# Language adapter with layer norm and shared-plus-expert MLP, batches in pairs

A Trainium2 kernel in raw Bass, and a series of changes to it. Each change is traced through the code, then its result is given.

The kernel takes batches in pairs and loops over `GROUPS` hidden groups, applying to each batch an adapter (up-projection, Relu, down-projection, residual, normalisation) and then an MLP with shared and expert parts. Matrix products run on the tensor queue, most of them from operands split into a rounded `HI` and a remainder `LO`, and the MLP's up-projection is built from sums and differences of blocks. Eight single-bank PSUM tensors, `up_a`, `up_b`, `up_c`, `down[0]` to `down[3]` and `aux`, are shared by all phases, and the first pair has its own prologue that reuses them under `FIRST_BANKS`, `FIRST_B11`, `FIRST_C` and similar lists. Loads and stores are issued from the sync and scalar queues, while the scalar, vector and GpSimd queues do roundings, sums and statistics. Cross-queue order comes from explicit semaphore increments on the producer and a `wait_ge` on the consumer, with a fixed count or one computed per pair.

## The inputs

The reference program's inputs, by name, type and shape:

~~~text
x: float32 [16, 512, 512]
itok_B_0_8: int32 [16]
itok_B_0_7: int32 [16]
L0_cond_W1: float32 [10, 512, 128]
L0_cond_b1: float32 [10, 128]
L0_cond_W2: float32 [10, 128, 512]
L0_cond_b2: float32 [10, 512]
L0_cond_gamma: float32 [10, 512]
L0_cond_beta: float32 [10, 512]
L1_cond_W1: float32 [512, 2048]
L1_cond_b1: float32 [2048]
L1_cond_W2: float32 [2048, 384]
L1_cond_b2: float32 [384]
L1_cond_We: float32 [8, 2048, 128]
L1_cond_be: float32 [8, 128]
~~~

## The kernel

This version passes the check below. Parts that the changes do not touch are left out, as marked.

~~~python
import numpy as np
import concourse.bass as bass
from concourse import mybir
P = 128
class Pair:
    def __init__(self, index):
        self.index = index
    def batch(self, b):
        return self.index * 2 + b
    def count(self, per_pair, extra):
        return self.index * per_pair + extra
    def front(self, per_pair, extra):
        return (self.index - 1) * per_pair + extra
def build(nc, xT, x, lang, expert, a_w1, a_b1, a_w2, a_b2, a_gamma, a_beta,
          m_w1, m_b1, m_w2, m_b2, m_we, m_be, out):
    f32, f32r = mybir.dt.float32, mybir.dt.float32r
    ALU, ACT = mybir.AluOpType, mybir.ActivationFunctionType
    EPS = 1e-5
    BATCHES, TOK, D = x.shape
    HID = m_b1.shape[0] * m_b1.shape[1]
    SHARED, PART = m_w2.shape[1], m_we.shape[-1]
    LANGS, EXPERTS = a_w1.shape[0], m_we.shape[0]
    PAIRS = BATCHES // 2
    KC = D // P
    TT = TOK // P
    HC = HID // P
    GROUPS = HC // 2
    WIDE = PART + SHARED + PART
# ... lines 29 to 43 left out
    HI, LO = 0, 1
# ... lines 45 to 83 left out
    w1_kept = nc.dram_tensor("w1_kept", [GROUPS, P, 2, 7, 2 * P], f32r, kind="Internal").ap()
    w2_kept = nc.dram_tensor("w2_kept", [GROUPS, P, 2, 2, SHARED], f32r, kind="Internal").ap()
    up_a, up_b, up_c = (nc.alloc_psum_tensor(f"up_{n}", [P, TOK], f32) for n in "abc")
    down = [nc.alloc_psum_tensor(f"down{t}", [P, D], f32) for t in range(TT)]
    aux = nc.alloc_psum_tensor("aux", [P, TOK], f32)
    def sem(name):
        return nc.alloc_semaphore(name)
    def sems(name, n):
        return [sem(f"{name}{j}") for j in range(n)]
# ... lines 93 to 95 left out
    in_xT = [sems(f"in_xT{b}_", KC) for b in range(2)]
    in_x = [sems(f"in_x{b}_", TT) for b in range(2)]
    in_aw = [sems(f"in_aw{b}_", 2) for b in range(2)]
    in_b1, in_vec, in_gamma, in_mb = (sems(n, 2) for n in ("in_b1_", "in_vec", "in_gamma", "in_mb"))
    in_const, in_first_aw = sem("in_const"), sem("in_first_aw")
    out_done = [sems(f"out_done{b}_", TT) for b in range(2)]
    pe_p = [None, *sems("pe_p", 8)[1:]]
    pe_h, pe_y = sems("pe_h", 2), sems("pe_y", 2)
    pe_a1, pe_a2 = sem("pe_a1"), sem("pe_a2")
    pe_tr = sems("pe_tr", 2)
    act_s1, act_gelu, act_ghi = sem("act_s1"), sem("act_gelu"), sems("act_ghi", 2)
    act_xhi, act_h0, act_h0hi = sem("act_xhi"), sem("act_h0"), sem("act_h0hi")
    act_b12, act_bhi, act_thi = sem("act_b12"), sem("act_bhi"), sem("act_thi")
    act_w1hi, act_w2hi = sem("act_w1hi"), sem("act_w2hi")
    dve_q, dve_u2, dve_c12, dve_c22, dve_c21 = (sem(n) for n in ("dve_q", "dve_u2", "dve_c12", "dve_c22", "dve_c21"))
    dve_glo = sems("dve_glo", 2)
    dve_xlo, dve_h0lo, b_low, dve_t = (sem(n) for n in ("dve_xlo", "dve_h0lo", "b_low", "dve_t"))
    pool_var = sem("pool_var")
    dve_u, dve_st, dve_mv, dve_var, dve_gm, dve_x1 = (
# ... lines 115 to 129 left out
    def raw(ap):
        return ap.bitcast(f32)
    def xT_tile(m, b, k):
        return (g[:, b, k % 2, k // 2], g_raw[:, b, k % 2, k // 2]) if m is first else (xTs[:, k % 2], xTs_raw[:, k % 2])
    def aw_tile(m, b, n):
        return (xTs[:, n], xTs_raw[:, n]) if m is first and b == 1 else (aw[:, n], aw_raw[:, n])
    def h0_tile(m, b):
        return (bo[:, T4, 1], bo_raw[:, T4, 1]) if m is first and b == 1 else (h0[:, :], h0_raw[:, :])
    def b21_raw(c):
# ... lines 139 to 152 left out
    def nth(i, k, tile):
        order = (C11, C21, C12, C22) if i is first and k == 0 else (C11, C12, C22, C21)
        return order.index(tile) + 1
    def group_done(eng, pr, b, k):
        if k % 2 == 0:
            eng.wait_ge(pe_h[b], pr.count(GROUPS // 2, k // 2 + 1))
        else:
            eng.wait_ge(pe_y[b], pr.count(2 * GROUPS, TT * (k // 2 + 1)))
    def slots_free(eng, i, b, k):
        if k >= 2:
# ... lines 163 to 165 left out
    ADAPTER_UP = {0: (0, 0), 1: (0, 2), 2: (1, 0), 3: (1, 2)}
    ADAPTER_DOWN = {2: (0, 0), 3: (0, 2), 4: (1, 0), 5: (1, 2)}
    ADAPTER_WEIGHTS = {0: (0, 0), 1: (0, 1), 2: (1, 0), 4: (1, 1)}
    FIRST_BANKS = down, (up_b, up_c, aux, down[0])
    FIRST_B11, FIRST_B21 = (down[3], down[1]), (down[2], down[1])
    FIRST_B12, FIRST_B22 = (down[3], up_b), (aux, down[0])
    FIRST_C = up_a, down[2], down[1], up_c
    WARMING = 12, 2, 0, 0
# ... lines 174 to 184 left out
    def b_count(i, of, c):
        order = (B11, B21, B22) if i is first else (B11, B22, B21)
        return i.count(6, order.index(of) * 2 + c + 1)
    def first_hi(eng, tile, of_w, of_x, c, opens):
        s = slice(c * P, (c + 1) * P)
        x_hi = bo[:, of_x, c, HI, :]
        eng.matmul(FIRST_C[tile][:, :], w1[:, 0, HI, of_w, s], x_hi, start=opens, stop=False, skip_group_check=True)
        eng.matmul(FIRST_C[tile][:, :], w1[:, 0, LO, of_w, s], x_hi, start=False, stop=False, skip_group_check=True)
    def first_lo(eng, tile, of_w, of_x, c, closes):
        s = slice(c * P, (c + 1) * P)
        last = eng.matmul(FIRST_C[tile][:, :], w1[:, 0, HI, of_w, s], bo[:, of_x, c, LO, :], start=False,
                          stop=closes, skip_group_check=True)
        if closes:
            last.then_inc(pe_first, 1)
# ... lines 199 to 293 left out
    def pe_p4(eng, i, k):
# ... lines 295 to 297 left out
        up_product(eng, i, up_b, k, A22, T4, False, True).then_inc(pe_p[4], 1)
    def pe_down(eng, pr, b, k, halves=range(2)):
        opens, closes = k % 2 == 0, k % 2 == 1
        if pr is first:
            eng.wait_ge(dve_w2, k + 1)
        else:
            eng.wait_ge(dve_w2, GROUPS)
            eng.wait_ge(in_w2[k % 2], pr.count(8 * GROUPS, 16 * (k // 2 + 1)))
        eng.wait_ge(pool_e[b], pr.count(GROUPS, k + 1))
        cols = slice(b * PART, b * PART + D)
        for h in halves:
            eng.wait_ge(dve_glo[b], pr.count(2 * GROUPS, 2 * k + h + 1))
            for t in range(TT):
                if opens and h == 0:
                    if b == 1:
                        eng.wait_ge(dve_out[0], pr.count(4 * GROUPS, 2 * TT * (k // 2) + 2 * (t + 1)))
                    elif pr is first and k == 0:
                        eng.wait_ge(act_gelu, 4)
                        eng.wait_ge(act_b12, 2)
                        eng.wait_ge(dve_t, 6)
                    else:
                        eng.wait_ge(dve_out[1], pr.count(2 * GROUPS, TT * (k // 2 - 1) + t + 1))
                s = slice(t * P, (t + 1) * P)
                last = three_passes(eng, down[t][:, :], g[:, b, k % 2, h, HI, s], g[:, b, k % 2, h, LO, s],
                                    w2[:, k % 2, h, HI, cols], w2[:, k % 2, h, LO, cols],
                                    opens and h == 0, closes and h == 1)
                if closes and h == 1:
                    last.then_inc(pe_y[b], 1)
        if opens and 1 in halves:
            last.then_inc(pe_h[b], 1)
    def pe_adapter_up(eng, m, b, k, bank=aux):
        if k == 0:
            eng.wait_ge(aw_split, m.front(4, 2 * b + 1))
# ... lines 331 to 335 left out
            else:
                eng.wait_ge(act_h0, m.count(2, 1))
        eng.wait_ge(dve_xlo, m.front(2 * KC, b * KC + k + 1))
        tile, wt = xT_tile(m, b, k)[0], aw_tile(m, b, 0)[0]
        s = slice(k * P, (k + 1) * P)
        three_passes(eng, bank[:, :], wt[:, HI, s], wt[:, LO, s], tile[:, HI, :], tile[:, LO, :],
                     k == 0, k == KC - 1).then_inc(pe_a1, 1)
    def pe_adapter_down(eng, m, b, t, bank):
        if t == 0:
# ... lines 345 to 348 left out
        three_passes(eng, bank[:, :], h[:, HI, s], h[:, LO, s], wt[:, HI, :], wt[:, LO, :],
                     True, True).then_inc(pe_a2, 1)
    def pe_first_up_part(eng, b, bank, k):
        if k == 0:
            eng.wait_ge(in_aw[b][0], 16)
        if b == 0 and k == 2:
            eng.wait_ge(in_first_aw, 16)
        eng.wait_ge(in_xT[b][k], 16)
        eng.matmul(bank[:, :], aw_tile(first, b, 0)[1][:, LO, k * P:(k + 1) * P], xT_tile(first, b, k)[1][:, LO, :],
                   start=k == 0, stop=k == KC - 1, skip_group_check=True).then_inc(pe_a1, 1)
    def pe_first_up(eng, b, bank):
        for k in range(KC):
            pe_first_up_part(eng, b, bank, k)
    def pe_first_x_part(eng, b, t, k):
        bank = FIRST_BANKS[b][t]
        if b == 0:
            eng.wait_ge(in_xT[b][k], 16)
            source = xT_tile(first, b, k)[1][:, LO, :]
        else:
            eng.wait_ge(act_xb, k + 1)
            source = xb_tile(k)
        if b == 1 and k == 0 and t == 2:
            eng.wait_ge(act_h0, 1)
        if b == 1 and k == 0 and t == 3:
            eng.wait_ge(dve_x1, 1)
        last = eng.matmul(bank[:, k * P:(k + 1) * P], source[:, t * P:(t + 1) * P],
                          ident[:, :], is_transpose=True, start=k == 0, stop=k == KC - 1, skip_group_check=True)
        if b == 0 and k == KC - 1:
            last.then_inc(pe_x, 1)
    def pe_first_x(eng, t):
        for k in range(KC):
            pe_first_x_part(eng, 1, t, k)
    def pe_first_b2(eng, t):
        if t == 0:
            eng.wait_ge(act_ones, 1)
            eng.wait_ge(dve_b2lo, 1)
        eng.wait_ge(dve_first_beta, t + 1)
        eng.matmul(FIRST_BANKS[0][t][:, :], ones_row[0:B2_ROWS, :], b2_row[:, HI, :], start=False, stop=False,
                   skip_group_check=True)
    def pe_first_down(eng, b, t):
        s = slice(t * P, (t + 1) * P)
        if t == 0:
            eng.wait_ge(act_h0, b + 1)
            eng.wait_ge(in_aw[b][1], 16)
        eng.matmul(FIRST_BANKS[b][t][:, :], h0_tile(first, b)[1][:, LO, s], aw_tile(first, b, 1)[1][:, LO, :],
                   start=False, stop=True, skip_group_check=True).then_inc(pe_a2, 1)
    def pe_transpose(eng, m, b, c, bank=aux):
        for t in range(TT):
            last = eng.transpose(bank[:, t * P:(t + 1) * P], x1[:, b, t, c * P:(c + 1) * P], ident[:, :])
        last.then_inc(pe_tr[b], 1)
    def pe_first_transpose(eng, of, c, bank):
        for t in range(TT):
            col = (of == B21) * 2 * P + c * P
            last = eng.matmul(bank[:, t * P:(t + 1) * P], x1[:, 0, t, col:col + P], ident[:, :], is_transpose=True,
                              start=t == 0, stop=False, skip_group_check=True)
        last.then_inc(pe_tr[0], 1)
    def pe_first_low(eng, of, c, bank):
        n = b_count(first, of, c)
        eng.wait_ge(act_minus, 1)
        eng.wait_ge(act_kept, n)
        eng.wait_ge(act_bhi, n)
        eng.matmul(bank[:, :], minus[:, :], bo[:, of, c, HI, :], start=False, stop=True,
                   skip_group_check=True).then_inc(pe_lo, 1)
    def pe_first_b12(eng, t):
        eng.wait_ge(dve_x1, TT + t + 1)
        for c in range(2):
            last = eng.transpose(FIRST_B12[c][:, t * P:(t + 1) * P], x1[:, 1, t, c * P:(c + 1) * P], ident[:, :])
            if t == TT - 1:
                last.then_inc(pe_tr[1], 1)
    def pe_first_group(eng, i):
        for c in range(2):
# ... lines 420 to 426 left out
        for c in range(2):
            eng.wait_ge(act_bhi, b_count(i, B22, c))
            first_hi(eng, C12, A12, B22, c, False)
            first_hi(eng, C22, A22, B22, c, False)
        for c in range(2):
            eng.wait_ge(b_low, b_count(i, B22, c))
            first_lo(eng, C12, A12, B22, c, c == 1)
            first_lo(eng, C22, A22, B22, c, c == 1)
    def pe_step(eng, i, m, k):
# ... lines 436 to 446 left out
        if m and k == GROUPS - 1:
            eng.wait_ge(dve_x1, m.count(2 * TT, 2 * TT))
            eng.wait_ge(dve_c21, seven(i, k))
            pe_transpose(eng, m, 1, 0, up_b)
            eng.wait_ge(act_h0, m.count(2, 2))
            pe_transpose(eng, m, 0, 0)
        if k % 2 == 0:
# ... lines 454 to 518 left out
    def act_g(eng, i, k, tile):
        b, h = ((0, 0), (1, 0), (1, 1), (0, 1))[tile]
        if i is first and k == 0:
            eng.wait_ge(pe_first, nth(i, k, tile))
        elif tile == C11:
            eng.wait_ge(pe_p[2], seven(i, k + 1))
        elif tile == C12:
            eng.wait_ge(dve_c12, seven(i, k + 1))
        elif tile == C22:
            eng.wait_ge(dve_c22, seven(i, k + 1))
        else:
            eng.wait_ge(dve_c21, seven(i, k + 1))
        slots_free(eng, i, b, k)
        values = g_raw[:, b, k % 2, h, LO, :]
        source = FIRST_C[tile][:, :] if i is first and k == 0 else (up_a[:, :], u2[:, :], q[:, :], values)[tile]
        j = k + h * GROUPS
        eng.activation(values, source, ACT.Gelu, bias=m_b1_sb[:, j:j + 1]).then_inc(act_gelu, 1)
        if i is not first or k > 0 or tile in (C12, C22):
            act_g_hi(eng, i, k, tile)
    def act_g_hi(eng, i, k, tile):
        b, h = ((0, 0), (1, 0), (1, 1), (0, 1))[tile]
        values = g_raw[:, b, k % 2, h, LO, :]
        eng.wait_ge(act_gelu, i.count(4 * GROUPS, 4 * k + nth(i, k, tile)))
        eng.copy(g[:, b, k % 2, h, HI, :], values).then_inc(act_ghi[b], 1)
    def act_xT_hi(eng, m, b, k):
        tile, values = xT_tile(m, b, k)
        eng.wait_ge(in_xT[b][k], m.count(16, 16))
        eng.copy(tile[:, HI, :], values[:, LO, :]).then_inc(act_xhi, 1)
    def act_relu(eng, m, b, bank=aux):
        tile, values = h0_tile(m, b)
        eng.wait_ge(pe_a1, m.count(2 * KC, (b + 1) * KC))
        eng.wait_ge(in_b1[b], m.count(16, 16))
        if m is not first:
            eng.wait_ge(pe_a2, m.count(2 * TT, b * TT))
            if b == 0:
                eng.wait_ge(dve_t, m.count(8, 0))
                eng.wait_ge(pool_tlo, m.count(8, 0))
        eng.activation(values[:, LO, :], bank[:, :], ACT.Relu, bias=a_b1_sb[:, b:b + 1]).then_inc(act_h0, 1)
        if m is first:
            return
        eng.wait_ge(act_h0, m.count(2, b + 1))
        eng.copy(tile[:, HI, :], values[:, LO, :]).then_inc(act_h0hi, 1)
    def act_aw_hi(eng, m, b, n):
        tile, values = aw_tile(m, b, n)
        eng.wait_ge(in_aw[b][n], m.count(16, 16))
        eng.copy(tile[:, HI, :], values[:, LO, :]).then_inc(aw_rounded, 1)
    def act_first_xb(eng, k):
        eng.wait_ge(in_xT[1][k], 16)
        eng.wait_ge(in_b2[1], 16 * KC)
        eng.activation(xb_tile(k), xT_tile(first, 1, k)[1][:, LO, :], ACT.Identity,
                       bias=b2_column[:, k:k + 1]).then_inc(act_xb, 1)
    def act_first_hi(eng, of, c, bank):
        eng.wait_ge(pe_tr[0], b_count(first, of, c))
        eng.copy(bo[:, of, c, HI, :], bank[:, :]).then_inc(act_bhi, 1)
    def act_first_keep(eng, of, c, bank):
        kept = t1[:, c, :] if of == B11 else b21_raw(c)
        eng.copy(kept, bank[:, :]).then_inc(act_kept, 1)
    def act_first_low(eng, of, c, bank):
        eng.wait_ge(pe_lo, b_count(first, of, c))
        eng.copy(bo[:, of, c, LO, :], bank[:, :]).then_inc(b_low, 1)
    def act_first_b12_hi(eng, c):
        eng.wait_ge(pe_tr[1], c + 1)
        eng.copy(bo[:, B12, c, HI, :], FIRST_B12[c][:, :]).then_inc(act_first_b12, 1)
    def act_first_w_hi(eng, n):
        s = slice(n * A22, n * A22 + 2)
        eng.wait_ge(in_w1raw[0], 48)
        eng.copy(w1[:, 0, HI, s, :], w1_raw[:, 0, LO, s, :]).then_inc(act_first_w, 1)
    def act_b12_copy(eng, m, c, bank=aux):
        eng.wait_ge(pe_tr[1], m.count(KC, c + 1))
        if m is first:
            eng.wait_ge(dve_t, c + 1)
        eng.copy(b12[:, c, :], bank[:, :]).then_inc(act_b12, 1)
    def act_b11_hi(eng, m, c, bank=aux):
        eng.wait_ge(pe_tr[0], m.count(KC, c + 1))
        eng.wait_ge(pe_p[1], seven(m, 0))
        eng.copy(bo[:, B11, c, HI, :], bank[:, :]).then_inc(act_bhi, 1)
    def act_b22_hi(eng, m, c, bank=aux):
        eng.wait_ge(pe_tr[1], m.count(KC, 2 + c + 1))
        eng.wait_ge(pe_p[3], seven(m, 0))
        eng.copy(bo[:, B22, c, HI, :], bank[:, :]).then_inc(act_bhi, 1)
    def act_b21_hi(eng, m, c, bank=aux):
        eng.wait_ge(pe_tr[0], m.count(KC, 2 + c + 1))
        eng.wait_ge(pe_p[2], seven(m, 0))
        eng.copy(bo[:, B21, c, HI, :], bank[:, :]).then_inc(act_bhi, 1)
    def t_order(i):
        if i is first:
            return [(T1, 0), (T1, 1), (T2, 0), (T2, 1), (T3, 0), (T3, 1), (T4, 0), (T4, 1)]
        return [(T1, 0), (T1, 1), (T3, 0), (T2, 0), (T3, 1), (T2, 1), (T4, 0), (T4, 1)]
    T_PRODUCT = {T1: 5, T2: 6, T3: 7, T4: 4}
    def t_values(of, c):
        return {T1: t1[:, c, :], T2: t2_raw(c)}.get(of, bo_raw[:, of, c, LO, :])
    def act_t_hi(eng, m, of, c):
        eng.wait_ge(dve_t, m.count(8, t_order(m).index((of, c)) + 1))
        eng.wait_ge(pe_p[T_PRODUCT[of]], seven(m, 0))
        eng.copy(bo[:, of, c, HI, :], t_values(of, c)).then_inc(act_thi, 1)
    def act_w1_hi(eng, k):
        eng.wait_ge(pool_s, 4 * k)
        eng.copy(w1[:, k % 2, HI, :, :], w1_raw[:, k % 2, LO, :, :]).then_inc(act_w1hi, 1)
# ... lines 617 to 619 left out
    def act_expert_hi(eng, b, k):
        hi, lo, values = expert_tiles(b, k)
        eng.wait_ge(in_e[b][k % 2], 16)
        eng.copy(hi, values).then_inc(act_eh[b], 1)
    def act_second_step(eng, i, m):
        act_first_sum(eng, i, 1)
# ... lines 626 to 706 left out
    def dve_sum_q(eng, i, k):
        eng.wait_ge(pe_p[5], seven(i, k + 1))
        eng.wait_ge(act_s1, seven(i, k + 1))
        if i is not first or k > 1:
            eng.wait_ge(act_gelu, i.count(4 * GROUPS, 4 * (k - 1) + nth(i, k - 1, C22)))
        eng.tensor_tensor(q[:, :], up_c[:, :], s1[:, :], ALU.add).then_inc(dve_q, 1)
    def dve_sum_u2(eng, i, k):
        eng.wait_ge(pe_p[6], seven(i, k + 1))
        if i is first:
            eng.wait_ge(act_s1, seven(i, k + 1))
        if i is not first or k > 1:
            eng.wait_ge(act_gelu, i.count(4 * GROUPS, 4 * (k - 1) + nth(i, k - 1, C12)))
        eng.tensor_tensor(u2[:, :], up_b[:, :], s1[:, :], ALU.add).then_inc(dve_u2, 1)
    def dve_sum_c12(eng, i, k):
        eng.wait_ge(pe_p[3], seven(i, k + 1))
        eng.wait_ge(dve_u2, seven(i, k + 1))
        eng.tensor_tensor(u2[:, :], up_c[:, :], u2[:, :], ALU.add).then_inc(dve_c12, 1)
    def dve_sum_c22(eng, i, k):
        eng.wait_ge(pe_p[7], seven(i, k + 1))
        eng.wait_ge(dve_q, seven(i, k + 1))
        eng.tensor_tensor(q[:, :], up_b[:, :], q[:, :], ALU.add).then_inc(dve_c22, 1)
    def dve_sum_c21(eng, i, k):
        eng.wait_ge(pe_p[4], seven(i, k + 1))
        slots_free(eng, i, 0, k)
        eng.tensor_tensor(g_raw[:, 0, k % 2, 1, LO, :], up_b[:, :], s1[:, :], ALU.add).then_inc(dve_c21, 1)
    def dve_g_lo(eng, i, k, tile):
        b, h = ((0, 0), (1, 0), (1, 1), (0, 1))[tile]
# ... lines 734 to 736 left out
    def dve_down_sum(eng, pr, b, k, tiles=range(TT)):
        for t in tiles:
            eng.wait_ge(pe_y[b], pr.count(2 * GROUPS, TT * (k // 2) + t + 1))
            if k == 1:
                eng.wait_ge(pool_res, pr.count(2 * TT, b * TT + t + 1))
            if b == 0:
                if k > 1:
                    eng.wait_ge(dve_out[0], pr.count(4 * GROUPS, 2 * TT * (k // 2 - 1) + 2 * (t + 1)))
                eng.tensor_tensor(resid[:, 0, t, SHARED:D], down[t][:, 0:PART], resid[:, 0, t, SHARED:D],
                                  ALU.add).then_inc(dve_out[0], 1)
                eng.tensor_tensor(resid[:, 0, t, 0:SHARED], down[t][:, PART:D], resid[:, 0, t, 0:SHARED],
                                  ALU.add).then_inc(dve_out[0], 1)
            else:
                if k > 1:
                    eng.wait_ge(dve_out[1], pr.count(2 * GROUPS, TT * (k // 2 - 1) + t + 1))
                eng.tensor_tensor(resid[:, 1, t, :], down[t][:, :], resid[:, 1, t, :],
                                  ALU.add).then_inc(dve_out[1], 1)
    def dve_xT_lo(eng, m, b, k):
        tile, values = xT_tile(m, b, k)
        eng.wait_ge(act_xhi, m.front(2 * KC, b * KC + k + 1))
        eng.tensor_tensor(tile[:, LO, :], values[:, LO, :], raw(tile[:, HI, :]), ALU.subtract).then_inc(dve_xlo, 1)
    def dve_h0_lo(eng, m, b):
        tile, values = h0_tile(m, b)
        eng.wait_ge(act_h0hi, m.front(2, b + 1))
        eng.tensor_tensor(tile[:, LO, :], values[:, LO, :], raw(tile[:, HI, :]), ALU.subtract).then_inc(dve_h0lo, 1)
    def dve_add_adapter(eng, m, b, t, bank):
        n = b * TT + t + 1
        eng.wait_ge(pe_a2, m.count(2 * TT, n))
        eng.wait_ge(pool_xb, m.front(4 * TT, 2 * n))
        eng.tensor_tensor(x1[:, b, t, :], bank[:, :], x1[:, b, t, :], ALU.add).then_inc(dve_u, 1)
    def dve_moments(eng, m, b, t):
        n = b * TT + t + 1
# ... lines 769 to 773 left out
        eng.wait_ge(dve_mv, m.count(2 * TT, n))
        eng.tensor_scalar(var_eps[:, n - 1:n], mean_var[:, b, t, 1:2], EPS, None, ALU.add).then_inc(dve_var, 1)
        if t == 0:
            eng.wait_ge(in_gamma[b], m.count(16, 16))
# ... lines 778 to 784 left out
    def dve_first_x_beta(eng, t):
# ... lines 786 to 788 left out
        eng.tensor_tensor(x1[:, 0, t, :], FIRST_BANKS[0][t][:, :], vec_tile(first, 0, BETA),
                          ALU.add).then_inc(dve_first_beta, 1)
    def dve_first_moments(eng, b, t, bank):
        n = b * TT + t + 1
# ... lines 793 to 802 left out
    def dve_first_finish(eng, b, t, bank):
# ... lines 804 to 810 left out
        eng.scalar_tensor_tensor(out=x1[:, b, t, :], in0=bank[:, :], scalar=rstd[:, n - 1:n],
                                 in1=x1[:, b, t, :], op0=ALU.mult, op1=ALU.add).then_inc(dve_x1, 1)
    def dve_finish(eng, m, b, t):
        n = b * TT + t + 1
# ... lines 815 to 823 left out
    def dve_b_lo(eng, m, of, c, bank=aux):
        eng.wait_ge(act_bhi, b_count(m, of, c))
        eng.tensor_tensor(bo[:, of, c, LO, :], bank[:, :], raw(bo[:, of, c, HI, :]),
                          ALU.subtract).then_inc(b_low, 1)
# ... lines 828 to 848 left out
    def dve_t3(eng, m, c, bank=aux):
        eng.wait_ge(act_bhi, b_count(m, B22, c))
        if m is first:
            eng.wait_ge(act_b12, c + 1)
        eng.wait_ge(pe_p[7], seven(m, 0))
        eng.tensor_tensor(bo_raw[:, T3, c, LO, :], bank[:, :], b12[:, c, :], ALU.subtract).then_inc(dve_t, 1)
    def dve_t2(eng, m, c, bank=aux):
        eng.wait_ge(act_bhi, b_count(m, B22, c))
        eng.wait_ge(pe_a2, m.count(2 * TT, 2 * TT))
        eng.wait_ge(dve_t, m.count(8, c + 1))
        eng.tensor_tensor(t2_raw(c), bank[:, :], t1[:, c, :], ALU.subtract).then_inc(dve_t, 1)
# ... lines 860 to 867 left out
    def dve_w1_lo(eng, k):
        eng.wait_ge(act_w1hi, k)
        eng.tensor_tensor(w1[:, k % 2, LO, :, :], w1_raw[:, k % 2, LO, :, :], raw(w1[:, k % 2, HI, :, :]),
                          ALU.subtract).then_inc(dve_w1, 1)
    def dve_w2_lo(eng, k):
        eng.wait_ge(act_w2hi, k + 1)
        eng.tensor_tensor(w2[:, k % 2, :, LO, PART:D], w2_raw[:, k % 2, :, LO, PART:D],
                          raw(w2[:, k % 2, :, HI, PART:D]), ALU.subtract).then_inc(dve_w2, 1)
# ... lines 876 to 1064 left out
    def pool_first_x_beta(eng, t):
        eng.wait_ge(in_first_x[t], 16)
        if t == 0:
            eng.wait_ge(in_vec[1], 16)
        eng.tensor_tensor(x1[:, 1, t, :], x1[:, 1, t, :], vec_tile(first, 1, BETA), ALU.add).then_inc(pool_first_beta, 1)
    def pool_first_w1_lo(eng, n):
        if n < 2:
            s = slice(n * A22, n * A22 + 2)
            eng.wait_ge(act_first_w, n + 1)
        else:
            s = slice(A11, A22)
            eng.wait_ge(act_w1hi, GROUPS)
        eng.tensor_tensor(w1[:, 0, LO, s, :], w1_raw[:, 0, LO, s, :], raw(w1[:, 0, HI, s, :]),
                          ALU.subtract).then_inc(pool_w1, 1)
    def pool_rsqrt(eng, m, b, t):
        n = b * TT + t + 1
        if m is first:
            eng.wait_ge(dve_mv, n)
            eng.tensor_scalar(var_eps[:, n - 1:n], mean_var[:, b, t, 1:2], EPS, None, ALU.add).then_inc(pool_var, 1)
            eng.wait_ge(pool_var, n)
        else:
            eng.wait_ge(dve_var, m.front(2 * TT, n))
        eng.tensor_tensor(rstd[:, n - 1:n], var_eps[:, n - 1:n], minus_half[:, :], ALU.pow).then_inc(pool_rstd, 1)
# ... lines 1088 to 1112 left out
    def pool_weight_sums(eng, k, parts=range(4)):
        w = w1_raw[:, k % 2, LO]
        eng.wait_ge(in_w1raw[k % 2], 48 * (k // 2 + 1))
        if 0 in parts:
            eng.tensor_tensor(w[:, S1, :], a21[:, k % 2, :], w[:, A22, :], ALU.add).then_inc(pool_s, 1)
        if 1 in parts:
            eng.tensor_tensor(w[:, S3, :], w[:, A11, :], a21[:, k % 2, :], ALU.subtract).then_inc(pool_s, 1)
        if 2 in parts:
            eng.wait_ge(pool_s, 4 * k - 3)
            eng.tensor_tensor(w[:, S2, :], w[:, S1, :], w[:, A11, :], ALU.subtract).then_inc(pool_s, 1)
        if 3 in parts:
            eng.wait_ge(pool_s, 4 * k - 1)
            eng.tensor_tensor(w[:, S4, :], w[:, A12, :], w[:, S2, :], ALU.subtract).then_inc(pool_s, 1)
# ... lines 1126 to 1230 left out
    def load_aw(eng, m, b, n, language):
        if m is not first:
            if n == 0:
                eng.wait_ge(pe_a1, m.count(2 * KC, b * KC))
            else:
                eng.wait_ge(pe_a2, m.count(2 * TT, b * TT))
        src = a_w1 if n == 0 else a_w2
        eng.dma_start(aw_tile(m, b, n)[1][:, LO, :], src[language, :, :]).then_inc(in_aw[b][n], 16)
# ... lines 1239 to 1242 left out
    def load_b1(eng, m, b, language):
        if m is not first:
            eng.wait_ge(act_h0, m.count(2, b - 1))
        eng.dma_start(a_b1_sb[:, b:b + 1], a_b1[language, :, :]).then_inc(in_b1[b], 16)
# ... lines 1247 to 1257 left out
    def load_b2_column(eng, language):
        for k in range(KC):
            eng.dma_start(b2_column[:, k:k + 1], a_b2_columns[language, k, :, :]).then_inc(in_b2[1], 16)
# ... lines 1261 to 1263 left out
    def load_first_beta(eng, b, language):
        eng.dma_start(vec_tile(first, b, BETA), a_beta[language, :, :].to_broadcast([P, D])).then_inc(in_vec[b], 16)
    def load_gamma(eng, m, b, language):
        if m is not first:
            eng.wait_ge(dve_gm, m.count(2 * TT, b * TT))
        eng.dma_start(vec_tile(m, b, GAMMA), a_gamma[language, :, :].to_broadcast([P, D])).then_inc(in_gamma[b], 16)
    def load_x(eng, m, b, ts=range(TT)):
        for t in ts:
            if m is not first:
                eng.wait_ge(dve_x1, m.count(2 * TT, (b - 1) * TT + t + 1))
            eng.dma_start(xs[:, t, :], x[m.batch(b), t * P:(t + 1) * P, :]).then_inc(in_x[b][t], 16)
    def load_expert_bias(eng, m, b, expert_id):
        eng.wait_ge(pool_res, m.count(2 * TT, 0))
# ... lines 1277 to 1280 left out
    def load_w1_raw(eng, k):
# ... lines 1282 to 1286 left out
        w, of = w1_raw[:, k % 2, LO], k % GROUPS
        eng.dma_start(w[:, A11:A12 + 1, :], m_w1[of, :, :].rearrange("p (a n) -> p a n", a=2)).then_inc(in_w1raw[k % 2], 16)
        to = w[:, A21, :] if k == 0 else a21[:, k % 2, :]
        eng.dma_start(to, m_w1[of + GROUPS, :, 0:2 * P]).then_inc(in_w1raw[k % 2], 16)
# ... lines 1291 to 1310 left out
        eng.wait_ge(kept_w2[k % 2], 8 * GROUPS)
        slots_free(eng, i, 0, k)
        slots_free(eng, i, 1, k)
        eng.dma_start(raw(w2[:, k % 2, :, :, PART:D]), raw(w2_kept[k, :, :, :, :])).then_inc(in_w2[k % 2], 16)
    def load_experts(eng, k, experts):
        for b in range(2):
            cols = slice(0, PART) if b == 0 else slice(D, WIDE)
            eng.dma_start(w2_raw[:, k % 2, :, LO, cols],
                          m_we_groups[experts[b], k // 2, k % 2, :, :, :]).then_inc(in_e[b][k % 2], 16)
    def store(eng, i, b):
        for t in range(TT):
            if b == 0:
                eng.wait_ge(dve_out[0], i.count(4 * GROUPS, 3 * GROUPS + 2 * (t + 1)))
            else:
                eng.wait_ge(dve_out[1], i.count(2 * GROUPS, 3 * GROUPS // 2 + t + 1))
            eng.dma_start(out[i.batch(b), t * P:(t + 1) * P, :], resid[:, b, t, :]).then_inc(out_done[b][t], 16)
    def language_of(eng, m, b):
        return eng.value_load(lang[0:1, m.batch(b):m.batch(b) + 1], min_val=0, max_val=LANGS - 1)
    def expert_ids(eng, i):
        return [eng.value_load(expert[0:1, i.batch(b):i.batch(b) + 1], min_val=0, max_val=EXPERTS - 1) for b in range(2)]
    def sp_early(eng, m, language):
# ... lines 1332 to 1334 left out
    def sp_pair(eng, i, m, after, ids):
# ... lines 1336 to 1340 left out
        for k in range(GROUPS):
            if i is first:
                if k == 0:
                    eng.wait_ge(pe_a1, 2 * KC)
                    eng.wait_ge(pe_a2, 2 * TT)
                    sp_early(eng, m, language_a)
# ... lines 1347 to 1411 left out
    def run(eng, step):
        for n, i in enumerate(pairs):
            for k in range(GROUPS):
                step(eng, i, pairs[n + 1] if n + 1 < PAIRS else None, k)
    with nc.Block() as block:
        @block.sync
        def _(eng):
            language = language_of(eng, first, 0)
            load_first_aw(eng, language)
            load_first_beta(eng, 0, language)
            load_first_b2(eng, language)
            load_b1(eng, first, 0, language)
            load_aw(eng, first, 0, 1, language)
            load_gamma(eng, first, 0, language)
            for k in range(KC):
                load_xT(eng, first, 1, k)
            load_w1_raw(eng, 0)
            eng.dma_start(m_b1_sb[:, :], m_b1).then_inc(in_const, 16)
            load_w1_raw(eng, 1)
            load_first_x(eng)
            load_w2_raw(eng, 0)
            experts = expert_ids(eng, first)
            load_experts(eng, 0, experts)
            load_w2_raw(eng, 1)
            load_experts(eng, 1, experts)
            for b in range(2):
                eng.dma_start(m_bias[:, b, 0:SHARED], m_b2.to_broadcast([P, SHARED])).then_inc(in_mb[b], 16)
                load_expert_bias(eng, first, b, experts[b])
            ids = experts, language_of(eng, pairs[1], 0)
            for n, i in enumerate(pairs):
                ids = sp_pair(eng, i, pairs[n + 1] if n + 1 < PAIRS else None,
                              pairs[n + 2] if n + 2 < PAIRS else None, ids)
            for b in range(2):
                store(eng, last_pair, b)
            for b in range(2):
                for t in range(TT):
                    eng.wait_ge(out_done[b][t], 16 * PAIRS)
        @block.tensor
        def _(eng):
            eng.wait_ge(pool_ident, 1)
            for k in range(KC):
                for _ in range(WARMING[k]):
                    eng.transpose(up_c[:, 0:P], ident[:, :], ident[:, :])
                for t in range(TT):
                    pe_first_x_part(eng, 0, t, k)
            pe_first_up(eng, 0, aux)
            pe_first_b2(eng, 0)
            pe_first_b2(eng, 1)
            for t in range(TT):
                pe_first_down(eng, 0, t)
                if t + 2 < TT:
                    pe_first_b2(eng, t + 2)
            pe_first_up(eng, 1, up_a)
            pe_first_x(eng, 0)
            pe_first_x(eng, 1)
            pe_first_down(eng, 1, 0)
            pe_first_down(eng, 1, 1)
            pe_first_x(eng, 2)
            pe_first_x(eng, 3)
            eng.wait_ge(dve_x1, TT)
            for c in range(2):
                pe_first_transpose(eng, B11, c, FIRST_B11[c])
# ... lines 1474 to 1476 left out
            eng.wait_ge(pool_w1, 2)
            for c in range(2):
                eng.wait_ge(act_bhi, b_count(first, B11, c))
                first_hi(eng, C11, A11, B11, c, c == 0)
            for c in range(2):
                pe_first_low(eng, B11, c, FIRST_B11[c])
            eng.wait_ge(act_bhi, b_count(first, B21, 0))
            first_hi(eng, C11, A12, B21, 0, False)
            pe_first_low(eng, B21, 0, FIRST_B21[0])
            eng.wait_ge(dve_x1, TT + 2)
            first_hi(eng, C21, A21, B11, 0, True)
            eng.wait_ge(b_low, 2)
            pe_first_transpose(eng, B21, 1, FIRST_B21[1])
            for c in range(2):
                first_lo(eng, C11, A11, B11, c, False)
            pe_first_b12(eng, 0)
            pe_first_b12(eng, 1)
            first_hi(eng, C21, A21, B11, 1, False)
            pe_first_low(eng, B21, 1, FIRST_B21[1])
            for c in range(2):
                first_lo(eng, C21, A21, B11, c, False)
            eng.wait_ge(act_bhi, b_count(first, B21, 1))
            first_hi(eng, C11, A12, B21, 1, False)
            pe_first_b12(eng, 2)
            pe_first_b12(eng, 3)
            for c in range(2):
                pe_transpose(eng, first, 1, 2 + c, FIRST_B22[c])
            eng.wait_ge(b_low, 4)
            for c in range(2):
                first_lo(eng, C11, A12, B21, c, c == 1)
            first_half(eng, C21, A22, B21, False, True)
            run(eng, pe_step)
            pe_down(eng, last_pair, 0, GROUPS - 1)
            pe_down(eng, last_pair, 1, GROUPS - 2)
            pe_down(eng, last_pair, 1, GROUPS - 1)
        @block.scalar
        def _(eng):
            for k in range(KC):
                load_xT(eng, first, 0, k)
            eng.wait_ge(pool_c, 4)
            eng.activation(act_spare[:, :], minus_half[:, :], ACT.Gelu).then_inc(act_ready, 1)
            eng.copy(ones_row[:, :], ones_row_raw[:, :]).then_inc(act_ones, 1)
            language = language_of(eng, first, 1)
            load_aw(eng, first, 1, 0, language)
            load_b2_column(eng, language)
            load_b1(eng, first, 1, language)
            act_relu(eng, first, 0)
            load_aw(eng, first, 1, 1, language)
            load_first_beta(eng, 1, language)
            load_gamma(eng, first, 1, language)
            eng.wait_ge(pool_minus, 1)
            eng.copy(minus[:, :], minus_raw[:, :]).then_inc(act_minus, 1)
            for k in range(KC):
                act_first_xb(eng, k)
            act_first_w_hi(eng, 0)
            act_first_w_hi(eng, 1)
            act_relu(eng, first, 1, up_a)
            act_w2_hi(eng, 0)
            for c in range(2):
                act_first_hi(eng, B11, c, FIRST_B11[c])
            for c in range(2):
                act_first_keep(eng, B11, c, FIRST_B11[c])
            act_first_hi(eng, B21, 0, FIRST_B21[0])
            act_first_keep(eng, B21, 0, FIRST_B21[0])
            for c in range(2):
                act_first_low(eng, B11, c, FIRST_B11[c])
            act_w2_hi(eng, 1)
            act_first_hi(eng, B21, 1, FIRST_B21[1])
            act_first_keep(eng, B21, 1, FIRST_B21[1])
            for c in range(2):
                act_first_low(eng, B21, c, FIRST_B21[c])
            act_first_b12_hi(eng, 0)
            act_first_b12_hi(eng, 1)
            act_b22_hi(eng, first, 0, FIRST_B22[0])
            act_b22_hi(eng, first, 1, FIRST_B22[1])
            for c in range(2):
                act_t_hi(eng, first, T1, c)
                act_b12_copy(eng, first, c, FIRST_B12[c])
            act_w1_hi(eng, 1)
            for c in range(2):
                act_t_hi(eng, first, T2, c)
            eng.wait_ge(in_const, 16)
            act_g(eng, first, 0, C11)
            act_g(eng, first, 0, C21)
            for c in range(2):
                act_xT_hi(eng, pairs[1], 0, c)
            act_aw_hi(eng, pairs[1], 0, 0)
            for c in range(2):
                act_t_hi(eng, first, T3, c)
            run(eng, act_step)
            act_g(eng, last_pair, GROUPS - 1, C21)
        @block.vector
        def _(eng):
            for t in range(TT):
                dve_first_x_beta(eng, t)
                if t == 0:
                    dve_b2_lo(eng)
            for t in range(TT):
                dve_first_moments(eng, 0, t, FIRST_BANKS[0][t])
                if t > 0:
                    dve_first_finish(eng, 0, t - 1, FIRST_BANKS[0][t - 1])
            dve_first_finish(eng, 0, 3, FIRST_BANKS[0][3])
            for t in range(TT):
                dve_first_moments(eng, 1, t, FIRST_BANKS[1][t])
                if t > 0:
                    dve_first_finish(eng, 1, t - 1, FIRST_BANKS[1][t - 1])
            dve_first_finish(eng, 1, 3, FIRST_BANKS[1][3])
            dve_w2_lo(eng, 0)
            for c in range(2):
                dve_first_b12_lo(eng, c)
                dve_first_t1(eng, c)
            for c in range(2):
                dve_t2(eng, first, c, FIRST_B22[c])
            for c in range(2):
                dve_b_lo(eng, first, B22, c, FIRST_B22[c])
            dve_w1_lo(eng, 1)
            for c in range(2):
                dve_t3(eng, first, c, FIRST_B22[c])
            for c in range(2):
                dve_xT_lo(eng, pairs[1], 0, c)
            dve_w2_lo(eng, 1)
            run(eng, dve_step)
            dve_sum_c21(eng, last_pair, GROUPS - 1)
            dve_g_lo(eng, last_pair, GROUPS - 1, C21)
            dve_down_sum(eng, last_pair, 0, GROUPS - 1)
            dve_down_sum(eng, last_pair, 1, GROUPS - 1)
        @block.gpsimd
        def _(eng):
            eng.memset(minus_half[:, :], -0.5).then_inc(pool_c, 1)
            eng.memset(ident[:, :], 0.0).then_inc(pool_c, 1)
            eng.memset(ones[:, :, :], 1.0).then_inc(pool_c, 1)
            eng.memset(ones_row_raw[:, :], 1.0).then_inc(pool_c, 1)
            eng.wait_ge(pool_c, 4)
            eng.affine_select(out=ident[:, :], in_=ident[:, :], compare_op=ALU.not_equal, fill=1.0,
                              base=0, pattern=[[-1, P]], channel_multiplier=1).then_inc(pool_ident, 1)
            eng.memset(b2_row_raw[:, LO, :], 0.0).then_inc(pool_c, 1)
            eng.memset(minus_raw[:, :], 0.0).then_inc(pool_c, 1)
            eng.wait_ge(pool_c, 6)
            eng.affine_select(out=minus_raw[:, :], in_=minus_raw[:, :], compare_op=ALU.not_equal, fill=-1.0,
                              base=0, pattern=[[-1, P]], channel_multiplier=1).then_inc(pool_minus, 1)
            pool_b2_hi(eng)
            pool_rsqrt(eng, first, 0, 0)
            pool_rsqrt(eng, first, 0, 1)
            pool_rsqrt(eng, first, 0, 2)
            pool_first_w1_lo(eng, 0)
            pool_rsqrt(eng, first, 0, 3)
            pool_first_w1_lo(eng, 1)
            for t in range(TT):
                pool_first_x_beta(eng, t)
                if t == 2:
                    pool_weight_sums(eng, 1, (0,))
                pool_rsqrt(eng, first, 1, t)
            pool_weight_sums(eng, 1, (1, 2, 3))
            pool_expert(eng, first, 0, 0)
            run(eng, pool_step)
def kernel(x, itok_B_0_8, itok_B_0_7, L0_cond_W1, L0_cond_b1, L0_cond_W2, L0_cond_b2,
           L0_cond_gamma, L0_cond_beta, L1_cond_W1, L1_cond_b1, L1_cond_W2, L1_cond_b2,
           L1_cond_We, L1_cond_be):
    import concourse.bacc as bacc
    from concourse.bass_utils import run_bass_kernel_spmd
    B, S, D = x.shape
    L, _, A = L0_cond_W1.shape
    HID = L1_cond_W1.shape[1]
    E, _, PART = L1_cond_We.shape
    KC, HC = D // P, HID // P
# ... lines 1642 to 1661 left out
    args = [nc.dram_tensor(n, a.shape, mybir.dt.from_np(a.dtype), kind="ExternalInput").ap()
            for n, a in arrays.items()]
    out = nc.dram_tensor("out", (B, S, D), mybir.dt.float32, kind="ExternalOutput").ap()
# ... lines 1665 to 1667 left out
~~~

## The check

Each version is built for the chip and then run in the instruction-level simulator with its race detector on. The run must end, and the outputs must be finite and agree with the reference within bounds. A version can fail by a data race (a PSUM bank conflict among them), a semaphore race, a deadlock, NaN or inf, wrong values, a read of memory that it has not written, or a refusal by the build. The simulator fills memory that was never written with NaN and refuses most reads of bytes that still belong to an earlier tile.

## Change 1, to the kernel above

~~~diff
--- before.py
+++ after.py
@@ -1495,12 +1495,11 @@
             pe_first_low(eng, B21, 1, FIRST_B21[1])
             for c in range(2):
                 first_lo(eng, C21, A21, B11, c, False)
-            eng.wait_ge(act_bhi, b_count(first, B21, 1))
-            first_hi(eng, C11, A12, B21, 1, False)
             pe_first_b12(eng, 2)
             pe_first_b12(eng, 3)
             for c in range(2):
                 pe_transpose(eng, first, 1, 2 + c, FIRST_B22[c])
+            first_hi(eng, C11, A12, B21, 1, False)
             eng.wait_ge(b_low, 4)
             for c in range(2):
                 first_lo(eng, C11, A12, B21, c, c == 1)
@@ -1552,9 +1551,9 @@
             for c in range(2):
                 act_t_hi(eng, first, T1, c)
                 act_b12_copy(eng, first, c, FIRST_B12[c])
+            for c in range(2):
+                act_t_hi(eng, first, T2, c)
             act_w1_hi(eng, 1)
-            for c in range(2):
-                act_t_hi(eng, first, T2, c)
             eng.wait_ge(in_const, 16)
             act_g(eng, first, 0, C11)
             act_g(eng, first, 0, C21)
@@ -1589,9 +1588,9 @@
                 dve_t2(eng, first, c, FIRST_B22[c])
             for c in range(2):
                 dve_b_lo(eng, first, B22, c, FIRST_B22[c])
+            for c in range(2):
+                dve_t3(eng, first, c, FIRST_B22[c])
             dve_w1_lo(eng, 1)
-            for c in range(2):
-                dve_t3(eng, first, c, FIRST_B22[c])
             for c in range(2):
                 dve_xT_lo(eng, pairs[1], 0, c)
             dve_w2_lo(eng, 1)
~~~

The change moves the tensor queue's `first_hi` of `C11` with `B21` column 1 behind the `FIRST_B22` transposes without its own `act_bhi` wait, and puts the `T2` roundings and `dve_t3` ahead of `act_w1_hi` and `dve_w1_lo`. Two things are to be checked: whether `bo[:, B21, 1, HI, :]` is complete before that matmul reads it, and whether the reordered scalar and vector queues wait on each other without a cycle.

`act_first_hi` for `B21` column 1 writes `bo[:, B21, 1, HI, :]` and gives the fourth `act_bhi` increment, after two for `B11` and one for `B21` column 0. `pe_first_low(eng, B21, 1, FIRST_B21[1])` stands earlier in the tensor queue and waits for `act_bhi` at `b_count(first, B21, 1)` = 1 * 2 + 1 + 1 = 4, the value the deleted wait asked for. The steps now in front of the matmul write `down[3]`, `up_b`, `aux` and `down[0]`; `C11` accumulates in `up_a`. The operand is complete and the sum undisturbed.

The scalar queue runs `T1` with `act_b12_copy`, then `T2`, then `act_w1_hi(eng, 1)`. The vector queue runs `dve_t2`, `dve_b_lo`, `dve_t3`, `dve_w1_lo(eng, 1)`. `T2` waits for `dve_t` 3 and 4, raised by `dve_t2`. `dve_t3` waits for `act_b12` 1 and 2, raised before `T2`. `dve_w1_lo` waits for `act_w1hi` 1, whose producer needs `pool_s` 4, raised by the four parts of `pool_weight_sums(eng, 1, ...)`. Each of these waits is met by a step issued earlier than anything that depends on the waiter, so they close no circle.

Verdict: it passes the check.

Result: the version passed the check.

## Change 2, to the kernel above

~~~diff
--- before.py
+++ after.py
@@ -102,6 +102,7 @@
     pe_p = [None, *sems("pe_p", 8)[1:]]
     pe_h, pe_y = sems("pe_h", 2), sems("pe_y", 2)
     pe_a1, pe_a2 = sem("pe_a1"), sem("pe_a2")
+    pe_first_half, act_first_half = sem("pe_first_half"), sem("act_first_half")
     pe_tr = sems("pe_tr", 2)
     act_s1, act_gelu, act_ghi = sem("act_s1"), sem("act_gelu"), sems("act_ghi", 2)
     act_xhi, act_h0, act_h0hi = sem("act_xhi"), sem("act_h0"), sem("act_h0hi")
@@ -359,6 +360,24 @@
     def pe_first_up(eng, b, bank):
         for k in range(KC):
             pe_first_up_part(eng, b, bank, k)
+    def pe_first_up_halves(eng):
+        half = TOK // 2
+        for n in range(2):
+            for k in range(KC):
+                if n == 0 and k == 0:
+                    eng.wait_ge(in_aw[0][0], 16)
+                if n == 0 and k == 2:
+                    eng.wait_ge(in_first_aw, 16)
+                if n == 0:
+                    eng.wait_ge(in_xT[0][k], 16)
+                s = slice(n * half, (n + 1) * half)
+                last = eng.matmul(aux[:, s], aw_tile(first, 0, 0)[1][:, LO, k * P:(k + 1) * P],
+                                  xT_tile(first, 0, k)[1][:, LO, s], start=k == 0, stop=k == KC - 1,
+                                  skip_group_check=True)
+                if n == 1:
+                    last.then_inc(pe_a1, 1)
+                elif k == KC - 1:
+                    last.then_inc(pe_first_half, 1)
     def pe_first_x_part(eng, b, t, k):
         bank = FIRST_BANKS[b][t]
         if b == 0:
@@ -388,8 +407,11 @@
     def pe_first_down(eng, b, t):
         s = slice(t * P, (t + 1) * P)
         if t == 0:
+            eng.wait_ge(in_aw[b][1], 16)
+        if b == 0 and t == 0:
+            eng.wait_ge(act_first_half, 1)
+        elif t == 2 * (1 - b):
             eng.wait_ge(act_h0, b + 1)
-            eng.wait_ge(in_aw[b][1], 16)
         eng.matmul(FIRST_BANKS[b][t][:, :], h0_tile(first, b)[1][:, LO, s], aw_tile(first, b, 1)[1][:, LO, :],
                    start=False, stop=True, skip_group_check=True).then_inc(pe_a2, 1)
     def pe_transpose(eng, m, b, c, bank=aux):
@@ -558,6 +580,15 @@
             return
         eng.wait_ge(act_h0, m.count(2, b + 1))
         eng.copy(tile[:, HI, :], values[:, LO, :]).then_inc(act_h0hi, 1)
+    def act_first_relu(eng):
+        values, half = h0_tile(first, 0)[1], TOK // 2
+        eng.wait_ge(in_b1[0], 16)
+        eng.wait_ge(pe_first_half, 1)
+        eng.activation(values[:, LO, 0:half], aux[:, 0:half], ACT.Relu,
+                       bias=a_b1_sb[:, 0:1]).then_inc(act_first_half, 1)
+        eng.wait_ge(pe_a1, KC)
+        eng.activation(values[:, LO, half:TOK], aux[:, half:TOK], ACT.Relu,
+                       bias=a_b1_sb[:, 0:1]).then_inc(act_h0, 1)
     def act_aw_hi(eng, m, b, n):
         tile, values = aw_tile(m, b, n)
         eng.wait_ge(in_aw[b][n], m.count(16, 16))
@@ -746,6 +777,11 @@
                                   ALU.add).then_inc(dve_out[0], 1)
                 eng.tensor_tensor(resid[:, 0, t, 0:SHARED], down[t][:, PART:D], resid[:, 0, t, 0:SHARED],
                                   ALU.add).then_inc(dve_out[0], 1)
+            elif pr is last_pair and k == GROUPS - 1 and t == TT - 1:
+                eng.wait_ge(dve_out[1], pr.count(2 * GROUPS, TT * (k // 2 - 1) + t + 1))
+                for s in (slice(0, D // 2), slice(D // 2, D)):
+                    eng.tensor_tensor(resid[:, 1, t, s], down[t][:, s], resid[:, 1, t, s],
+                                      ALU.add).then_inc(dve_out[1], 1)
             else:
                 if k > 1:
                     eng.wait_ge(dve_out[1], pr.count(2 * GROUPS, TT * (k // 2 - 1) + t + 1))
@@ -1317,8 +1353,15 @@
             cols = slice(0, PART) if b == 0 else slice(D, WIDE)
             eng.dma_start(w2_raw[:, k % 2, :, LO, cols],
                           m_we_groups[experts[b], k // 2, k % 2, :, :, :]).then_inc(in_e[b][k % 2], 16)
+    def store_last_tile(eng, n):
+        s, t = slice(n * D // 2, (n + 1) * D // 2), TT - 1
+        eng.wait_ge(dve_out[1], last_pair.count(2 * GROUPS, 2 * GROUPS + n))
+        eng.dma_start(out[last_pair.batch(1), t * P:(t + 1) * P, s], resid[:, 1, t, s]).then_inc(out_done[1][t], 16)
     def store(eng, i, b):
         for t in range(TT):
+            if i is last_pair and b == 1 and t == TT - 1:
+                store_last_tile(eng, 1)
+                return
             if b == 0:
                 eng.wait_ge(dve_out[0], i.count(4 * GROUPS, 3 * GROUPS + 2 * (t + 1)))
             else:
@@ -1445,7 +1488,7 @@
                 store(eng, last_pair, b)
             for b in range(2):
                 for t in range(TT):
-                    eng.wait_ge(out_done[b][t], 16 * PAIRS)
+                    eng.wait_ge(out_done[b][t], 16 * PAIRS + (16 if (b, t) == (1, TT - 1) else 0))
         @block.tensor
         def _(eng):
             eng.wait_ge(pool_ident, 1)
@@ -1454,13 +1497,12 @@
                     eng.transpose(up_c[:, 0:P], ident[:, :], ident[:, :])
                 for t in range(TT):
                     pe_first_x_part(eng, 0, t, k)
-            pe_first_up(eng, 0, aux)
-            pe_first_b2(eng, 0)
-            pe_first_b2(eng, 1)
-            for t in range(TT):
-                pe_first_down(eng, 0, t)
-                if t + 2 < TT:
-                    pe_first_b2(eng, t + 2)
+            pe_first_up_halves(eng)
+            for n in (0, 2):
+                pe_first_b2(eng, n)
+                pe_first_b2(eng, n + 1)
+                pe_first_down(eng, 0, n)
+                pe_first_down(eng, 0, n + 1)
             pe_first_up(eng, 1, up_a)
             pe_first_x(eng, 0)
             pe_first_x(eng, 1)
@@ -1520,7 +1562,7 @@
             load_aw(eng, first, 1, 0, language)
             load_b2_column(eng, language)
             load_b1(eng, first, 1, language)
-            act_relu(eng, first, 0)
+            act_first_relu(eng)
             load_aw(eng, first, 1, 1, language)
             load_first_beta(eng, 1, language)
             load_gamma(eng, first, 1, language)
@@ -1565,6 +1607,7 @@
                 act_t_hi(eng, first, T3, c)
             run(eng, act_step)
             act_g(eng, last_pair, GROUPS - 1, C21)
+            store_last_tile(eng, 0)
         @block.vector
         def _(eng):
             for t in range(TT):
~~~

The change computes the first adapter up-projection in two token halves of `aux`, each with its own Relu, and splits the last output tile's sum and store into column halves, with the two stores issued from two queues. Two things are to be checked: whether tensor writes and scalar reads of bank `aux` never overlap in time, and whether `dve_out[1]` and `out_done[1][TT - 1]` count each half exactly.

`aux` is `[P, TOK]` in float32, and with `TT` of 4 that is 512 columns, 2048 bytes, one PSUM bank on all 128 partitions. `pe_first_up_halves` issues four matmuls into `aux[:, 0:256]` and then four into `aux[:, 256:512]`. Its input waits are all under `n == 0`, so the second four follow directly. The fourth matmul raises `pe_first_half`, and `act_first_relu` reads `aux[:, 0:half]` after `eng.wait_ge(pe_first_half, 1)`.

That wait orders the read behind matmuls one to four only. Matmuls five to eight write the same bank while the Relu reads it, and the `pe_a1` wait comes after that read. The Trainium skill's PSUM page says that two engines on one bank and quadrant collide even on disjoint columns, and that the colliding read mostly gets wrong data. This is a real race on the chip.

The counts at the other place agree. The last tile's halves bring `dve_out[1]` to `2 * GROUPS` and `2 * GROUPS + 1` within the pair, as `store_last_tile` expects, and its two stores give `out_done[1][TT - 1]` the extra 16.

Verdict: it fails with a data race.

Result: the version failed with a data race.

~~~text
PsumBankConflict: PSUM bank conflict (core 0): Activation READ(aux) and the earlier PE WRITE(aux) both use PSUM bank 7, partitions 0-31, and nothing orders them: the earlier instruction is PE instruction #38 and engine Activation is only synchronized with PE instructions through #34. Two engines may not access one 2048-byte PSUM bank within the same 32-partition quadrant at the same time, reads included and whether or not their bytes overlap (here partitions 0-127 on PE and 0-127 on Activation): the bank is one single-ported RAM per partition and the hardware does not arbitrate. On trn2 the NEFF runs to completion and NRT reports TRAINIUM_NC_ERROR_TYPE_PSUM_COLLISION (NRT_EXEC_COMPLETED_WITH_ERR, code 1004), a colliding read can return corrupted data and a colliding Activation or DVE write is mostly dropped; measured for every pairing of a PE write, an Activation read or write and a DVE read or write in one block, clean across quadrants and across banks. Order the two with a semaphore wait, or put them on different banks. (neuron-cc's scheduler fences such pairs, in a pass concourse does not run; Tile serializes the accesses to each PSUM bank.)
[cut]
~~~

## Change 3, to the kernel above

~~~diff
--- before.py
+++ after.py
@@ -1454,7 +1454,10 @@
                     eng.transpose(up_c[:, 0:P], ident[:, :], ident[:, :])
                 for t in range(TT):
                     pe_first_x_part(eng, 0, t, k)
-            pe_first_up(eng, 0, aux)
+                if k == 2:
+                    pe_first_up_part(eng, 0, aux, 0)
+            for k in range(1, KC):
+                pe_first_up_part(eng, 0, aux, k)
             pe_first_b2(eng, 0)
             pe_first_b2(eng, 1)
             for t in range(TT):
@@ -1483,15 +1486,14 @@
             eng.wait_ge(act_bhi, b_count(first, B21, 0))
             first_hi(eng, C11, A12, B21, 0, False)
             pe_first_low(eng, B21, 0, FIRST_B21[0])
-            eng.wait_ge(dve_x1, TT + 2)
-            first_hi(eng, C21, A21, B11, 0, True)
             eng.wait_ge(b_low, 2)
             pe_first_transpose(eng, B21, 1, FIRST_B21[1])
             for c in range(2):
                 first_lo(eng, C11, A11, B11, c, False)
             pe_first_b12(eng, 0)
             pe_first_b12(eng, 1)
-            first_hi(eng, C21, A21, B11, 1, False)
+            for c in range(2):
+                first_hi(eng, C21, A21, B11, c, c == 0)
             pe_first_low(eng, B21, 1, FIRST_B21[1])
             for c in range(2):
                 first_lo(eng, C21, A21, B11, c, False)
~~~

The change issues the first `aux` up-projection matmul before the last group of batch-0 transposes, and moves `C21`'s first `first_hi` behind `pe_first_b12(eng, 1)`, removing the explicit `dve_x1` wait. Two things are to be checked: whether `dve_first_finish` has read `up_c` before `C21` opens there, and whether the early matmul finds its operands loaded and `aux` undisturbed until the accumulation ends.

`FIRST_C[C21]` is `up_c`, which is also `FIRST_BANKS[1][1]`, the bank `dve_first_finish` reads for batch 1, tile 1. That instruction itself raises `dve_x1`; four increments come from batch 0, so it is number 6, `TT + 2`. `pe_first_b12(eng, 1)` waits for `TT + t + 1` = 6, and both `C21` calls now follow it on the tensor queue. The steps that lost the earlier wait write `down[1]`, `up_a`, `down[3]` and `up_b`. `up_b`'s reader is covered by the wait for 5 in `pe_first_b12(eng, 0)`, and `down[1]` and `down[3]` by `b_low` 2. `c == 0` still opens the group once.

`pe_first_up_part(eng, 0, aux, 0)` carries its own waits for `in_aw[0][0]` and `in_xT[0][0]`, so its operands are loaded wherever it is issued. The four transposes that follow write `FIRST_BANKS[0]`, which is `down`, and `WARMING[3]` is 0. The open sum in `aux` is left alone until parts 1 to 3 add to it with `start` false. `pe_a1` still reaches `KC` only after all four, and `act_relu` waits for that count.

Verdict: it passes the check.

Result: the version passed the check.

## Change 4, to the kernel above

This one passes the check and is taken as given; later changes start from it.

~~~diff
--- before.py
+++ after.py
@@ -102,6 +102,7 @@
     pe_p = [None, *sems("pe_p", 8)[1:]]
     pe_h, pe_y = sems("pe_h", 2), sems("pe_y", 2)
     pe_a1, pe_a2 = sem("pe_a1"), sem("pe_a2")
+    pe_first_half, act_first_half = sem("pe_first_half"), sem("act_first_half")
     pe_tr = sems("pe_tr", 2)
     act_s1, act_gelu, act_ghi = sem("act_s1"), sem("act_gelu"), sems("act_ghi", 2)
     act_xhi, act_h0, act_h0hi = sem("act_xhi"), sem("act_h0"), sem("act_h0hi")
@@ -359,6 +360,24 @@
     def pe_first_up(eng, b, bank):
         for k in range(KC):
             pe_first_up_part(eng, b, bank, k)
+    def pe_first_up_halves(eng):
+        half = TOK // 2
+        for n in range(2):
+            for k in range(KC):
+                if n == 0 and k == 0:
+                    eng.wait_ge(in_aw[0][0], 16)
+                if n == 0 and k == 2:
+                    eng.wait_ge(in_first_aw, 16)
+                if n == 0:
+                    eng.wait_ge(in_xT[0][k], 16)
+                s = slice(n * half, (n + 1) * half)
+                last = eng.matmul((up_b, aux)[n][:, s], aw_tile(first, 0, 0)[1][:, LO, k * P:(k + 1) * P],
+                                  xT_tile(first, 0, k)[1][:, LO, s], start=k == 0, stop=k == KC - 1,
+                                  skip_group_check=True)
+                if n == 1:
+                    last.then_inc(pe_a1, 1)
+                elif k == KC - 1:
+                    last.then_inc(pe_first_half, 1)
     def pe_first_x_part(eng, b, t, k):
         bank = FIRST_BANKS[b][t]
         if b == 0:
@@ -388,8 +407,11 @@
     def pe_first_down(eng, b, t):
         s = slice(t * P, (t + 1) * P)
         if t == 0:
+            eng.wait_ge(in_aw[b][1], 16)
+        if b == 0 and t == 0:
+            eng.wait_ge(act_first_half, 1)
+        elif t == 2 * (1 - b):
             eng.wait_ge(act_h0, b + 1)
-            eng.wait_ge(in_aw[b][1], 16)
         eng.matmul(FIRST_BANKS[b][t][:, :], h0_tile(first, b)[1][:, LO, s], aw_tile(first, b, 1)[1][:, LO, :],
                    start=False, stop=True, skip_group_check=True).then_inc(pe_a2, 1)
     def pe_transpose(eng, m, b, c, bank=aux):
@@ -558,6 +580,15 @@
             return
         eng.wait_ge(act_h0, m.count(2, b + 1))
         eng.copy(tile[:, HI, :], values[:, LO, :]).then_inc(act_h0hi, 1)
+    def act_first_relu(eng):
+        values, half = h0_tile(first, 0)[1], TOK // 2
+        eng.wait_ge(in_b1[0], 16)
+        eng.wait_ge(pe_first_half, 1)
+        eng.activation(values[:, LO, 0:half], up_b[:, 0:half], ACT.Relu,
+                       bias=a_b1_sb[:, 0:1]).then_inc(act_first_half, 1)
+        eng.wait_ge(pe_a1, KC)
+        eng.activation(values[:, LO, half:TOK], aux[:, half:TOK], ACT.Relu,
+                       bias=a_b1_sb[:, 0:1]).then_inc(act_h0, 1)
     def act_aw_hi(eng, m, b, n):
         tile, values = aw_tile(m, b, n)
         eng.wait_ge(in_aw[b][n], m.count(16, 16))
@@ -746,6 +777,11 @@
                                   ALU.add).then_inc(dve_out[0], 1)
                 eng.tensor_tensor(resid[:, 0, t, 0:SHARED], down[t][:, PART:D], resid[:, 0, t, 0:SHARED],
                                   ALU.add).then_inc(dve_out[0], 1)
+            elif pr is last_pair and k == GROUPS - 1 and t == TT - 1:
+                eng.wait_ge(dve_out[1], pr.count(2 * GROUPS, TT * (k // 2 - 1) + t + 1))
+                for s in (slice(0, D // 2), slice(D // 2, D)):
+                    eng.tensor_tensor(resid[:, 1, t, s], down[t][:, s], resid[:, 1, t, s],
+                                      ALU.add).then_inc(dve_out[1], 1)
             else:
                 if k > 1:
                     eng.wait_ge(dve_out[1], pr.count(2 * GROUPS, TT * (k // 2 - 1) + t + 1))
@@ -1317,8 +1353,15 @@
             cols = slice(0, PART) if b == 0 else slice(D, WIDE)
             eng.dma_start(w2_raw[:, k % 2, :, LO, cols],
                           m_we_groups[experts[b], k // 2, k % 2, :, :, :]).then_inc(in_e[b][k % 2], 16)
+    def store_last_tile(eng, n):
+        s, t = slice(n * D // 2, (n + 1) * D // 2), TT - 1
+        eng.wait_ge(dve_out[1], last_pair.count(2 * GROUPS, 2 * GROUPS + n))
+        eng.dma_start(out[last_pair.batch(1), t * P:(t + 1) * P, s], resid[:, 1, t, s]).then_inc(out_done[1][t], 16)
     def store(eng, i, b):
         for t in range(TT):
+            if i is last_pair and b == 1 and t == TT - 1:
+                store_last_tile(eng, 1)
+                return
             if b == 0:
                 eng.wait_ge(dve_out[0], i.count(4 * GROUPS, 3 * GROUPS + 2 * (t + 1)))
             else:
@@ -1445,7 +1488,7 @@
                 store(eng, last_pair, b)
             for b in range(2):
                 for t in range(TT):
-                    eng.wait_ge(out_done[b][t], 16 * PAIRS)
+                    eng.wait_ge(out_done[b][t], 16 * PAIRS + (16 if (b, t) == (1, TT - 1) else 0))
         @block.tensor
         def _(eng):
             eng.wait_ge(pool_ident, 1)
@@ -1454,13 +1497,12 @@
                     eng.transpose(up_c[:, 0:P], ident[:, :], ident[:, :])
                 for t in range(TT):
                     pe_first_x_part(eng, 0, t, k)
-            pe_first_up(eng, 0, aux)
-            pe_first_b2(eng, 0)
-            pe_first_b2(eng, 1)
-            for t in range(TT):
-                pe_first_down(eng, 0, t)
-                if t + 2 < TT:
-                    pe_first_b2(eng, t + 2)
+            pe_first_up_halves(eng)
+            for n in (0, 2):
+                pe_first_b2(eng, n)
+                pe_first_b2(eng, n + 1)
+                pe_first_down(eng, 0, n)
+                pe_first_down(eng, 0, n + 1)
             pe_first_up(eng, 1, up_a)
             pe_first_x(eng, 0)
             pe_first_x(eng, 1)
@@ -1520,7 +1562,7 @@
             load_aw(eng, first, 1, 0, language)
             load_b2_column(eng, language)
             load_b1(eng, first, 1, language)
-            act_relu(eng, first, 0)
+            act_first_relu(eng)
             load_aw(eng, first, 1, 1, language)
             load_first_beta(eng, 1, language)
             load_gamma(eng, first, 1, language)
@@ -1565,6 +1607,7 @@
                 act_t_hi(eng, first, T3, c)
             run(eng, act_step)
             act_g(eng, last_pair, GROUPS - 1, C21)
+            store_last_tile(eng, 0)
         @block.vector
         def _(eng):
             for t in range(TT):
@@ -1623,10 +1666,8 @@
             pool_first_w1_lo(eng, 1)
             for t in range(TT):
                 pool_first_x_beta(eng, t)
-                if t == 2:
-                    pool_weight_sums(eng, 1, (0,))
                 pool_rsqrt(eng, first, 1, t)
-            pool_weight_sums(eng, 1, (1, 2, 3))
+            pool_weight_sums(eng, 1)
             pool_expert(eng, first, 0, 0)
             run(eng, pool_step)
 def kernel(x, itok_B_0_8, itok_B_0_7, L0_cond_W1, L0_cond_b1, L0_cond_W2, L0_cond_b2,
~~~

## Change 5, on top of change 4

~~~diff
--- before.py
+++ after.py
@@ -1525,24 +1525,22 @@
             eng.wait_ge(act_bhi, b_count(first, B21, 0))
             first_hi(eng, C11, A12, B21, 0, False)
             pe_first_low(eng, B21, 0, FIRST_B21[0])
-            eng.wait_ge(dve_x1, TT + 2)
-            first_hi(eng, C21, A21, B11, 0, True)
             eng.wait_ge(b_low, 2)
             pe_first_transpose(eng, B21, 1, FIRST_B21[1])
             for c in range(2):
                 first_lo(eng, C11, A11, B11, c, False)
             pe_first_b12(eng, 0)
             pe_first_b12(eng, 1)
-            first_hi(eng, C21, A21, B11, 1, False)
+            for c in range(2):
+                first_hi(eng, C21, A21, B11, c, c == 0)
             pe_first_low(eng, B21, 1, FIRST_B21[1])
             for c in range(2):
                 first_lo(eng, C21, A21, B11, c, False)
-            eng.wait_ge(act_bhi, b_count(first, B21, 1))
-            first_hi(eng, C11, A12, B21, 1, False)
             pe_first_b12(eng, 2)
             pe_first_b12(eng, 3)
             for c in range(2):
                 pe_transpose(eng, first, 1, 2 + c, FIRST_B22[c])
+            first_hi(eng, C11, A12, B21, 1, False)
             eng.wait_ge(b_low, 4)
             for c in range(2):
                 first_lo(eng, C11, A12, B21, c, c == 1)
~~~

The change moves the `first_hi` call for `C21` on `B11` column 0 behind `pe_first_b12(eng, 1)`, where the one on column 1 already stood, moves the `C11` call on `B21` column 1 behind the `FIRST_B22` transposes, and removes their explicit waits. Two things are to be checked: whether `act_first_hi` has written `bo[:, B21, 1, HI, :]` before `C11` reads it, and whether `dve_first_finish` has finished with `up_c` before `C21` opens there.

`bo[:, B21, 1, HI, :]` is written by `act_first_hi(eng, B21, 1, FIRST_B21[1])`, the fourth scalar copy to raise `act_bhi`. On the tensor queue `pe_first_low(eng, B21, 1, FIRST_B21[1])` computes `n` as `b_count(first, B21, 1)` = 4 and waits for `act_bhi` 4, since its own matmul reads the same operand. The moved `C11` call comes later on that queue, behind `pe_first_b12` and the `FIRST_B22` transposes, whose banks are `down[3]`, `up_b`, `aux` and `down[0]`. `C11` keeps `up_a`, and its closing `first_lo` still follows.

`C21` accumulates in `up_c`, the bank of batch 1, tile 1 in `FIRST_BANKS`. The `dve_first_finish` that reads it raises `dve_x1` from 5 to 6, after four increments for batch 0 and one for tile 0. `pe_first_b12(eng, 1)` waits for `TT + 2` = 6 and now stands directly before both `C21` calls, so the deleted wait had the same value. The steps between write `down[1]`, `up_a`, `down[3]` and `up_b`; `b_low` 2 covers the readers of `down[1]` and `down[3]`, and the wait for 5 in `pe_first_b12(eng, 0)` covers that of `up_b`. Column 0 opens with `c == 0` and column 1 adds. Both `B11` operands were awaited through `act_bhi` 1 and 2 in the earlier `C11` loop.

Verdict: it passes the check.

Result: the version passed the check.
